# A change to a kernel

A Trainium2 kernel in raw Bass. Each change is traced through the code before it is run; then its result is given, and at the end why.

## The inputs

From the reference program:

~~~python
kernel_name = 'mk_audio_tower_d2_tok_audfeat512_r4_de65a2'
~~~

The reference program's inputs, by name, type and shape:

~~~text
x: float32 [32, 256, 7]
L0_tok_W: float32 [128, 4680]
L0_tok_b: float32 [128]
L0_attn_Wq: float32 [128, 128]
L0_attn_bq: float32 [128]
L0_attn_Wk: float32 [128, 128]
L0_attn_bk: float32 [128]
L0_ffn_Wr: float32 [128, 8]
L0_ffn_br: float32 [8]
L0_ffn_W1: float32 [8, 128, 512]
L0_ffn_b1: float32 [8, 512]
L0_ffn_W2: float32 [8, 512, 128]
L0_ffn_b2: float32 [8, 128]
L1_attn_Wq: float32 [128, 128]
L1_attn_bq: float32 [128]
L1_attn_Wk: float32 [128, 128]
L1_attn_bk: float32 [128]
L1_attn_Wv: float32 [128, 128]
L1_attn_bv: float32 [128]
L1_attn_Wo: float32 [128, 128]
L1_attn_bo: float32 [128]
L1_attn_rel_k: float32 [137, 16]
L1_attn_rel_v: float32 [137, 16]
L1_ffn_gate_w: float32 [64, 128]
L1_ffn_w1: float32 [64, 128, 64]
L1_ffn_w3: float32 [64, 128, 64]
L1_ffn_w2: float32 [64, 64, 128]
L1_ffn_sw1: float32 [128, 128]
L1_ffn_sw3: float32 [128, 128]
L1_ffn_sw2: float32 [128, 128]
~~~

## The kernel

This version passes the check below. Parts that the changes do not touch are left out, as marked.

~~~python
import concourse.bass as bass
from concourse import mybir
from contextlib import ExitStack
import numpy as np
FP32 = mybir.dt.float32
FP32R = mybir.dt.float32r
BF16 = mybir.dt.bfloat16
U32 = mybir.dt.uint32
ALU = mybir.AluOpType
ACT = mybir.ActivationFunctionType
AX = mybir.AxisListType
P = 128
B, T, CIN, D = 32, 256, 7, 128
L = T - 1
ROWS = (P, L - P)
C = CIN + 1
NT = 2 * B
EPS = 1e-5
G = 4
class Bench:
# ... lines 21 to 30 left out
    def sb(self, name, shape, dt=FP32):
        return self.stack.enter_context(self.nc.sbuf_tensor(f"{self.stage}_{name}", shape, dt))
    def ps(self, name, shape, dt=FP32):
        return self.stack.enter_context(self.nc.psum_tensor(f"{self.stage}_{name}", shape, dt))
    def sem(self, name):
        self.sems.append(self.nc.alloc_semaphore(f"{self.stage}_{name}"))
        return self.sems[-1]
class Ahead:
    def __init__(self, bench, tensors):
        self.loaded, self.tensors = bench.sem("loaded"), tensors
        self.sb = {name: bench.sb(name, shape) for name, (shape, _) in tensors.items()}
    def start(self, nc):
        with nc.Block() as block:
            @block.sync
            def _(sp):
                for name, (_, src) in self.tensors.items():
                    sp.dma_start(self.sb[name][:], src).then_inc(self.loaded, 16)
    def wait(self, eng):
        eng.wait_ge(self.loaded, 16 * len(self.tensors))
class Chain:
    def __init__(self, eng, sem, base=0):
        self.eng, self.sem, self.n = eng, sem, base
    def __call__(self, instruction):
        instruction.then_inc(self.sem, 1)
        self.n = self.n + 1
        self.eng.wait_ge(self.sem, self.n)
def outer(nc_eng, out, left, right, n, a, c):
    return nc_eng.tensor_tensor(
        out,
        left.unsqueeze(3).to_broadcast([P, n, a, c]),
        right.unsqueeze(2).to_broadcast([P, n, a, c]),
        ALU.mult)
THREE = ((0, 0), (0, 1), (1, 0))
def rest(engine, out, value, rounded):
    return engine.tensor_tensor(out, value, rounded.bitcast(FP32), ALU.subtract)
class Steps:
    def __init__(self, n, unroll):
        self.passes, self.unroll = n // unroll, unroll
    def run(self, engine, step, ahead):
        for n in range(-ahead, self.unroll):
            step(n // self.unroll, n % self.unroll)
        with engine.Fori(1, self.passes - 1) as i:
            for j in range(self.unroll):
                step(i, j)
        for j in range(self.unroll):
            step(self.passes - 1, j)
    def later(self, i, j, k):
        i, j = i + (j + k) // self.unroll, (j + k) % self.unroll
# ... lines 79 to 89 stand in the diff
        dt_sb = m.sb("dt", [P, 2])
# ... lines 91 to 99 stand in the diff
        r2v = m.sb("r2v", [P, 2, C ** 3])
        q2v = m.sb("q2v", [P, 2, C ** 3])
        r2v_p = [m.sb(f"r2v_{k}", [P, 2, C ** 3], FP32R) for k in "hl"]
        feat = [m.sb(f"feat_{k}", [P, 2, NA, P], FP32R) for k in "hl"]
        feat_low = m.sb("feat_low", [P, 2, 2, P], FP32R)
        w = m.sb("w", [P, NA + 2, C * D])
        w_p = [m.sb(f"w_{k}", [P, NA, C * D], FP32R) for k in "hl"]
# ... lines 107 to 114 stand in the diff
        small_ps = m.ps("small_ps", [P, 512])
        main_ps = [m.ps(f"main_ps{s}", [P, C * D]) for s in range(2)]
        e1_ps = main_ps[0]
        h_ps = small_ps[:, 0:2 * D].rearrange("p (s d) -> p s d", s=2)
        e2_ps = small_ps[:, 2 * D:2 * D + 2 * C * C]
        x_in, w_in, zeroed = m.sem("x_in"), m.sem("w_in"), m.sem("zeroed")
        vec, v_ready, e1_ready = m.sem("vec"), m.sem("v_ready"), m.sem("e1_ready")
        pre_ready, vq_ready, q2_pre_ready = m.sem("pre_ready"), m.sem("vq_ready"), m.sem("q2_pre_ready")
        e2_ready, low_ready, q2_ready = m.sem("e2_ready"), m.sem("low_ready"), m.sem("q2_ready")
        r2v_ready, q2v_ready = m.sem("r2v_ready"), m.sem("q2v_ready")
        r2v_round, r2v_rest = m.sem("r2v_round"), m.sem("r2v_rest")
        acc_ready, sum_ready = m.sem("acc_ready"), m.sem("sum_ready")
        w_round, w_rest = m.sem("w_round"), m.sem("w_rest")
        a3_ready, feat_round, feat_rest = m.sem("a3_ready"), m.sem("feat_round"), m.sem("feat_rest")
        main_ready, prod_ready, inc_ready = m.sem("main_ready"), m.sem("prod_ready"), m.sem("inc_ready")
        h_ready, h_done = m.sem("h_ready"), m.sem("h_done")
# ... lines 131 to 145 stand in the diff
            @block.vector
# ... lines 147 to 156 stand in the diff
                        v[0:n, :, s, 1:C],
                        x1[0:n, s, :].rearrange("p (b c) -> p b c", c=CIN),
                        x0[0:n, s, :].rearrange("p (b c) -> p b c", c=CIN), ALU.subtract)
# ... lines 160 to 196 stand in the diff
                    nc.vector.tensor_tensor(a3[:, s, :], a3_ps[:, s].rearrange("p j c -> p (j c)"), q2v[:, s, :],
                                            ALU.add).then_inc(sum_ready, 1)
                def combine(b, s, first=False):
                    dve.wait_ge(main_ready, 2 * b + s + 1)
                    if not first:
                        dve.wait_ge(inc_ready, 2 * b + s - 1)
                    nc.vector.tensor_tensor(
                        prod[:, s], main_ps[s][:].rearrange("p (c o) -> p c o", c=C),
                        vt[:, bass.ds(2 * b + s, 1), :].rearrange("p n c -> p (n c)").unsqueeze(2)
                        .to_broadcast([P, C, D]), ALU.mult).then_inc(prod_ready, 1)
                    dve.wait_ge(prod_ready, 2 * b + s + 1)
                    if s == 0 and not first:
                        dve.wait_ge(h_ready, b)
                    nc.vector.tensor_reduce(inc[:, s, :], prod[:, s].rearrange("p c o -> p o c"),
                                            AX.X, ALU.add).then_inc(inc_ready, 1)
                def finish(b):
                    dve.wait_ge(h_ready, b + 1)
                    nc.vector.tensor_tensor(h[:, bass.ds(2 * b, 2), :], h_ps,
                                            bias[:].unsqueeze(1).to_broadcast([P, 2, D]),
                                            ALU.add).then_inc(h_done, 1)
                    dve.wait_ge(h_done, b + 1)
                    for s in range(2):
                        nc.vector.bn_stats(stats[:, bass.ds(2 * b + s, 1), :].rearrange("p n k -> p (n k)"),
                                           h[:, bass.ds(2 * b + s, 1), :].rearrange("p n k -> p (n k)"))
                def feat_remainder(b, s):
                    dve.wait_ge(feat_round, 2 * b + s + 1)
# ... lines 223 to 237 stand in the diff
                features(1)
                feat_remainder(0, 1)
                total(1, 0)
                combine(0, 0, first=True)
                total(1, 1)
                feat_remainder(1, 0)
                features(2)
                combine(0, 1, first=True)
                feat_remainder(1, 1)
                total(2, 0)
                combine(1, 0)
                total(2, 1)
# ... lines 250 to 256 stand in the diff
                    combine(b, 0)
                    total(b + 1, 1)
# ... lines 259 to 264 stand in the diff
                combine(B - 2, 0)
                total(B - 1, 1)
                finish(B - 3)
                feat_remainder(B - 1, 0)
                combine(B - 2, 1)
                feat_remainder(B - 1, 1)
                combine(B - 1, 0)
                finish(B - 2)
                combine(B - 1, 1)
                finish(B - 1)
            @block.gpsimd
            def _(pool):
                vt = tile_view(v)
                def outer_q2(b, first=False):
                    pool.wait_ge(q2_ready, b + 1)
                    if not first:
                        pool.wait_ge(sum_ready, 2 * b)
                    outer(nc.gpsimd, q2v[:].rearrange("p n (a c) -> p n a c", c=C), q2[:],
                          vt[:, bass.ds(2 * b, 2), :], 2, C * C, C).then_inc(q2v_ready, 1)
# ... lines 284 to 296 stand in the diff
                    act.wait_ge(r2v_ready, b + 1)
                    nc.scalar.activation(r2v_p[0][:], r2v[:], ACT.Copy).then_inc(r2v_round, 1)
                def evacuate(b, s, first=False):
                    act.wait_ge(a3_ready, 2 * b + s + 1)
                    if not first:
                        act.wait_ge(main_ready, 2 * b - 1 + s)
                        act.wait_ge(feat_rest, 2 * b + s)
# ... lines 304 to 310 stand in the diff
                act.wait_ge(feat_rest, 1)
                evacuate(0, 1, first=True)
                rounded(1)
                evacuate(1, 0)
                rounded(2)
                evacuate(1, 1)
                with nc.scalar.Fori(1, B - 2) as b:
                    evacuate(b + 1, 0)
                    rounded(b + 2)
# ... lines 320 to 337 stand in the diff
                    if not first:
                        pe.wait_ge(feat_rest, 2 * b - 1 + s)
                    to = a3_ps[:, s].rearrange("p j c -> p (j c)")
                    for k in range(2):
                        if s == 1:
                            nc.tensor.matmul(to, after_r[:, P:T], r2v_p[k][:, 0, :], start=(k == 0), stop=False)
                        last = nc.tensor.matmul(to, after_r[:, 0:P], r2v_p[k][:, s, :],
# ... lines 345 to 358 left out
                def main(b, s, half, first=False):
# ... lines 360 to 364 left out
                    for j in range(NA):
                        for fk, wk in THREE:
                            nc.tensor.matmul(main_ps[s][:, cols], feat[fk][:, s, j, :], w_p[wk][:, j, cols],
# ... lines 368 to 373 left out
                def running_sum(b, first=False, ahead=3):
                    pe.wait_ge(q2_ready, b + ahead)
                    pe.wait_ge(inc_ready, 2 * b + 2)
                    if not first:
                        pe.wait_ge(h_done, b)
                    nc.tensor.matmul(h_ps[:, 0, :], upto[:, 0:P], inc[:, 0, :], start=True, stop=True)
                    nc.tensor.matmul(h_ps[:, 1, :], upto[:, P:T], inc[:, 0, :], start=True, stop=False)
# ... lines 381 to 386 stand in the diff
                nc.tensor.matmul(e1[:, :, 1, :], after[:, P:T], v[:, :, 0, :], start=False, stop=False,
# ... lines 388 to 394 stand in the diff
                turn(0, 0, first=True)
                turn(0, 1)
                pe.wait_ge(w_rest, 1)
                level2(1, first=True)
# ... lines 399 to 443 left out
def norm_factors(nc, stats, mean, rstd, stage):
    with Bench(nc, stage) as m:
        spread = m.sb("spread", [P, NT])
        var = m.sb("var", [P, NT])
        vec, var_ready, std_ready = m.sem("vec"), m.sem("var_ready"), m.sem("std_ready")
# ... lines 449 to 451 left out
            def _(dve):
                link = Chain(dve, vec)
                link(nc.vector.tensor_tensor(mean[:], mean_e, mean_o, ALU.add))
                link(nc.vector.tensor_scalar(mean[:], mean[:], 0.5, None, ALU.mult))
                link(nc.vector.tensor_tensor(spread[:], mean_e, mean_o, ALU.subtract))
                link(nc.vector.scalar_tensor_tensor(spread[:], spread[:], 0.25, spread[:],
                                                    ALU.mult, ALU.mult))
                link(nc.vector.tensor_tensor(var[:], m2_e, m2_o, ALU.add))
                link(nc.vector.scalar_tensor_tensor(var[:], var[:], 1.0 / D, spread[:],
                                                    ALU.mult, ALU.add))
                nc.vector.tensor_scalar(var[:], var[:], EPS, None, ALU.add).then_inc(var_ready, 1)
                dve.wait_ge(std_ready, 1)
                nc.vector.reciprocal(rstd[:], var[:])
            @block.scalar
            def _(act):
                act.wait_ge(var_ready, 1)
                nc.scalar.activation(var[:], var[:], ACT.Sqrt).then_inc(std_ready, 1)
# ... lines 469 to 477 left out
def fuzzy_attention(nc, K, h, mean, rstd, stats, wq, bq, wk, bk, behind):
    ident = K["ident"]
    INV = 1.0 / 0.3
    U = 8
    steps = Steps(B, U)
    later, old = steps.later, steps.old
    with Bench(nc, "fuz") as m:
        def ring(name, shape, n=2):
# ... lines 486 to 491 left out
        neg_max, total, inv, rise_by, fall_by = (ring(n, [P, 2]) for n in (
# ... lines 493 to 496 left out
        w_in = m.sem("w_in")
        (x_ready, turned, xT_ready, qk_done, qk_ready, score_done, max_ready, e_ready, inv_ready, by_ready,
         fall_ready, f_ready, fT_done, fT_ready, out_done, h_ready) = (m.sem(n) for n in (
# ... lines 500 to 505 left out
        with nc.Block() as block:
            @block.sync
            def _(sp):
                for dst, src in ((wq_sb, wq), (wk_sb, wk), (bq_sb, bq), (bk_sb, bk)):
                    sp.dma_start(dst[:], src).then_inc(w_in, 16)
                behind(sp)
                sp.wait_ge(w_in, 64)
            @block.vector
            def _(dve):
# ... lines 515 to 527 left out
                def factors(i, j):
# ... lines 529 to 533 left out
                    nc.vector.reciprocal(inv[r][:], total[r][:]).then_inc(inv_ready, 1)
# ... lines 535 to 565 left out
            def _(act):
# ... lines 567 to 577 left out
                def read_turned(i, j):
# ... lines 579 to 582 left out
                    nc.scalar.activation(xT[j % 2][:], turn_ps[:, 0, :], ACT.Copy).then_inc(xT_ready, 1)
# ... lines 584 to 600 left out
                def read_fT(i, j):
# ... lines 602 to 605 left out
                    nc.scalar.activation(fT[r][:], fT_ps[r][:], ACT.Copy).then_inc(fT_ready, 1)
# ... lines 607 to 676 left out
def clear_slots(x_slots, results, zeros, cleared, eng):
    per, again = zeros.shape[1] // D, 4
    n = per * again
    for r in range(0, SLOTS, P * n):
        eng.dma_start(x_slots[r:r + P * n, :].rearrange("(p k n) d -> p k (n d)", p=P, k=again),
                      zeros[:].unsqueeze(1).to_broadcast([P, again, per * D])).then_inc(cleared, 16)
    for y_slots, rows in results:
        eng.dma_start(y_slots[rows:rows + 1, :], zeros[0:1, 0:D]).then_inc(cleared, 16)
def router_logits(nc, K, h, mean, rstd, logits, gate, gate_bias, n_exp, stage):
    ident = K["ident"]
    with Bench(nc, stage) as m:
# ... lines 688 to 693 left out
        w_in, x_ready, turned, xT_ready, logit_done, read = (m.sem(n) for n in (
# ... lines 695 to 698 left out
        with nc.Block() as block:
            @block.sync
            def _(sp):
                sp.dma_start(gate_sb[:], gate).then_inc(w_in, 16)
                if gate_bias is not None:
                    sp.dma_start(bias[:], gate_bias.partition_broadcast(P)).then_inc(w_in, 16)
                sp.wait_ge(w_in, 16 * loads)
# ... lines 706 to 732 left out
            def _(act):
                def step(i, j):
                    g = 2 * i + j
                    act.wait_ge(turned, g + 1)
                    if old(i, j, 2):
                        act.wait_ge(logit_done, g - 1)
                    nc.scalar.activation(xT[j][:], turn_ps[j][:], ACT.Copy).then_inc(xT_ready, 1)
                steps.run(nc.scalar, step, 0)
# ... lines 741 to 766 left out
def route_top1(nc, K, logits, scatter_at, gather_at, tile_expert):
    wide = [P, NT, E0]
    with Bench(nc, "route0") as m:
        best, first, slot = m.sb("best", [P, NT]), m.sb("first", [P, NT]), m.sb("slot", [P, NT])
        work, onehot = m.sb("work", wide), m.sb("onehot", wide)
        onehot_b = m.sb("onehot_b", wide, BF16)
        total = m.sb("total", wide)
# ... lines 774 to 780 left out
        vec, onehot_ready, counted = m.sem("vec"), m.sem("onehot_ready"), m.sem("counted")
        with nc.Block() as block:
            @block.vector
            def _(dve):
# ... lines 785 to 811 left out
                upto, k, flip2 = n_tiles, 1, 0
                while k < E0:
# ... lines 814 to 816 left out
                    upto, flip2, k = nxt, 1 - flip2, 2 * k
# ... lines 818 to 831 left out
            def _(pe):
                pe.wait_ge(onehot_ready, 1)
                nc.tensor.matmul(within_ps[:], K["after_b"][:], onehot_b[:], start=True, stop=True)
                nc.tensor.matmul(total_ps[:], K["ones_b"][:], onehot_b[:], start=True, stop=True)\
                    .then_inc(counted, 1)
def scatter_rows(nc, h, mean, rstd, x_slots, scatter_at, n_to, stage):
    with Bench(nc, stage) as m:
# ... lines 839 to 841 left out
        x_ready, tick_ready = m.sem("x_ready"), m.sem("tick_ready")
        sent = [m.sem(f"sent{j}") for j in range(G)]
        with nc.Block() as block:
            @block.vector
            def _(dve):
                def rows(i, first=False):
                    for j in range(G):
                        if not first:
                            dve.wait_ge(sent[j], 16 * n_to * i)
                        nc.vector.tensor_copy(at[j][:].unsqueeze(2), scatter_at[:, 0:n_to, bass.ds(i * G + j, 1)])
                        normalise(nc, x[j][:], h, mean, rstd, i * G + j).then_inc(x_ready, 1)
                rows(0, first=True)
                with nc.vector.Fori(1, NT // G) as i:
                    rows(i)
            @block.gpsimd
            def _(pool):
                nc.gpsimd.memset(tick[:], 0.0).then_inc(tick_ready, 1)
                pool.wait_ge(tick_ready, 1)
                with nc.gpsimd.Fori(0, NT // G) as i:
                    for j in range(G):
                        pool.wait_ge(tick_ready, i * G + j + 1)
                        pool.wait_ge(x_ready, i * G + j + 1)
                        nc.gpsimd.tensor_tensor(tick[:, 1:2], tick[:, 0:1], tick[:, 0:1], ALU.mult)\
                            .then_inc(tick_ready, 1)
                        for k in range(n_to):
                            nc.gpsimd.indirect_dma_start(
                                x_slots[:], bass.IndirectOffsetOnAxis(ap=at[j][:, k:k + 1], axis=0),
                                x[j][:], None).then_inc(sent[j], 16)
                for j in range(G):
                    pool.wait_ge(sent[j], 16 * n_to * (NT // G))
def gather_rows(nc, h, stats, y_slots, gather_at, weight, n_from, stage):
    with Bench(nc, stage) as m:
# ... lines 874 to 876 left out
        at_ready, h_ready, tick_ready = m.sem("at_ready"), m.sem("h_ready"), m.sem("tick_ready")
        got = [m.sem(f"got{j}") for j in range(2 * G)]
# ... lines 879 to 907 left out
            def _(pool):
                nc.gpsimd.memset(tick[:], 0.0).then_inc(tick_ready, 1)
                pool.wait_ge(tick_ready, 1)
                with nc.gpsimd.Fori(0, NT // W) as i:
                    for j in range(W):
                        pool.wait_ge(tick_ready, i * W + j + 1)
                        pool.wait_ge(at_ready, i * W + j + 1)
                        nc.gpsimd.tensor_tensor(tick[:, 1:2], tick[:, 0:1], tick[:, 0:1], ALU.mult)\
                            .then_inc(tick_ready, 1)
                        for k in range(n_from):
                            nc.gpsimd.indirect_dma_start(
                                y[j][:, k, :], None, y_slots[:],
                                bass.IndirectOffsetOnAxis(ap=at[j][:, k:k + 1], axis=0)).then_inc(got[j], 16)
def experts_top1(nc, K, x_slots, y_slots, tile_expert, loaded):
    ident = K["ident"]
    HC = HID0 // P
    WIDE = HID0 + HC
    with Bench(nc, "exp0") as m:
# ... lines 926 to 935 left out
        x_in = [m.sem(f"x_in{j}") for j in range(4)]
        y_out = [m.sem(f"y_out{j}") for j in range(4)]
        turned, xT_ready, w1_ready, w2_ready, hid_done, hid_a, hid_v, y_done, y_ready = (m.sem(n) for n in (
# ... lines 939 to 941 left out
        with nc.Block() as block:
            @block.sync
            def _(sp):
                def load(n, j):
                    sp.dma_start(x[j][:], x_slots[bass.ds(n * P, P), :]).then_inc(x_in[j], 16)
                def step(i, j):
# ... lines 948 to 952 left out
                    sp.dma_start(y_slots[bass.ds(n * P, P), :], y[j][:]).then_inc(y_out[j], 16)
# ... lines 954 to 958 left out
                loaded.wait(sp)
            def hidden(eng, relu, i, j, k, ready):
                n = 4 * i + j
                eng.wait_ge(hid_done, n + 1)
                eng.wait_ge(w1_ready, n + 1)
                if old(i, j, 2):
                    eng.wait_ge(y_done, n - 1)
# ... lines 966 to 971 left out
            def _(dve):
# ... lines 973 to 1001 left out
                loaded.wait(dve)
                run(nc.vector, step, 3)
            @block.scalar
            def _(act):
                def read_turned(i, j):
# ... lines 1007 to 1010 left out
                    nc.scalar.activation(xT[j % 2][:], turn_ps[j % 2][:, 0:P], ACT.Copy).then_inc(xT_ready, 1)
                def weights(i, j):
# ... lines 1013 to 1016 left out
                    nc.scalar.activation(w2n[j % 2][:], w2_sb[:, bass.ds(ex, 1), :].rearrange("p a n -> p (a n)"),
                                         ACT.Copy).then_inc(w2_ready, 1)
# ... lines 1019 to 1026 left out
                loaded.wait(act)
                run(nc.scalar, step, 2)
            @block.tensor
            def _(pe):
                def turn(i, j):
                    n = 4 * i + j
                    pe.wait_ge(x_in[j], 16 * i + 16)
                    if old(i, j, 2):
                        pe.wait_ge(xT_ready, n - 1)
                    nc.tensor.transpose(turn_ps[j % 2][:, 0:P], x[j][:], ident[:]).then_inc(turned, 1)
# ... lines 1037 to 1068 left out
H, HD, MAX_REL = 8, 16, 68
HALF = 8
BQ = 2 * HALF
NBLK = T // BQ
GB = 4
NGRP = NBLK // GB
REACH = MAX_REL - 1
# ... lines 1076 to 1092 left out
def relative_attention(nc, K, h, mean, rstd, stats, o_rows, q_rows, weights):
    SCALE = 1.0 / float(D) ** 0.5
    ident = K["ident"]
    with Bench(nc, "rel") as m:
# ... lines 1097 to 1141 left out
        with nc.Block() as block:
# ... lines 1143 to 1293 left out
            def _(act):
                def read_x(b):
                    act.wait_ge(xT_done, b + 1)
                    nc.scalar.activation(xT[:], pa[:, 0, :], ACT.Copy).then_inc(xT_ready, 1)
# ... lines 1298 to 1312 left out
                def round_keys(b, g):
# ... lines 1314 to 1316 left out
                    nc.scalar.activation(k_grp_p[g % 2][0][:], k_grp[g % 2][:], ACT.Copy).then_inc(kh_ready, 1)
                def read_eT(b, g):
                    act.wait_ge(t_done, NGRP * b + g + 1)
                    nc.scalar.activation(eT[:, 0:2], t_ps[:, 0:2], ACT.Copy).then_inc(eT_a, 1)
# ... lines 1321 to 1351 left out
            def _(pool):
                wide = [P, 2 * NBLK, H, HALF]
                def queries(b, r, k):
                    wide = [P, 2 * NBLK, H, HALF]
                    pool.wait_ge(ql_ready, b + 1)
                    nc.gpsimd.tensor_tensor(
                        q_head[r][k][:],
                        q_p[k][:].bitcast(FP32).rearrange("p (n i) -> p n i", i=HALF).unsqueeze(2).to_broadcast(wide),
                        mask16[:].unsqueeze(1).unsqueeze(3).to_broadcast(wide), ALU.mult).then_inc(qh_ready, 1)
# ... lines 1361 to 1385 left out
            def _(dve):
# ... lines 1387 to 1389 left out
                def q_remainder(b):
                    dve.wait_ge(q_ready, b + 1)
                    rest(nc.vector, q_p[1][:], qT[:], q_p[0][:]).then_inc(ql_ready, 1)
                def positions(b, r):
                    wide = [P, 2 * NBLK, H, HALF]
                    dve.wait_ge(q_in, 16 * HALF * (b + 1))
                    nc.vector.tensor_tensor(
                        q_pos[r][:], q_rep[:].rearrange("p h (n i) -> p n h i", i=HALF),
                        mask16[:].unsqueeze(1).unsqueeze(1).to_broadcast(wide), ALU.mult).then_inc(qp_ready, 1)
                def keys_remainder(b, g):
                    dve.wait_ge(kh_ready, NGRP * b + g + 1)
                    rest(nc.vector, k_grp_p[g % 2][1][:], k_grp[g % 2][:], k_grp_p[g % 2][0][:]).then_inc(kl_ready, 1)
# ... lines 1402 to 1488 left out
def choose_and_send(nc, K, h, shift, rstd, x_slots, gather_at, weight, gate_w):
    ident = K["ident"]
    CT = 512 // E1N
    N = NT // CT
    wide, small = [P, CT, E1N], [P, TOPK1, CT]
    steps = Steps(N, 2)
    later, old = steps.later, steps.old
    with Bench(nc, "send") as m:
# ... lines 1497 to 1503 left out
        first = m.sb("first", small, BF16)
        both = [m.sb(f"both{j}", wide, BF16) for j in range(2)]
        before = m.sb("before", [P, E1N])
# ... lines 1507 to 1514 left out
        (w_in, vec, x_ready, turned, xT_ready, logit_done, logit_read, both_ready, sig_ready,
         count_done, at_ready, tick_ready) = (
            m.sem(n) for n in (
                "w_in vec x_ready turned xT_ready logit_done logit_read both_ready sig_ready "
                "count_done at_ready tick_ready").split())
        sent = [m.sem(f"sent{j}") for j in range(2)]
        PER_CHUNK = 16 * TOPK1 * CT
        LINKS_A, LINKS_B = 14, 18
        with nc.Block() as block:
            @block.sync
            def _(sp):
                sp.dma_start(gate_sb[:], gate_w).then_inc(w_in, 16)
                sp.wait_ge(w_in, 16)
            @block.vector
            def _(dve):
                def choose(i, j):
# ... lines 1531 to 1548 left out
                    nc.vector.tensor_tensor(both[j][:], mask[:], K["real"][:, bass.ds(c * CT, CT)].unsqueeze(2)
                                            .to_broadcast(wide), ALU.mult).then_inc(both_ready, 1)
# ... lines 1551 to 1611 left out
            def _(act):
# ... lines 1613 to 1628 left out
                def read_logits(i, j):
# ... lines 1630 to 1633 left out
                    nc.scalar.activation(logits[:], logit_ps[:], ACT.Copy).then_inc(logit_read, 1)
# ... lines 1635 to 1684 left out
def experts_top2(nc, K, x_slots, y_slots, w13, w2):
    ident = K["ident"]
    RT = 2 * CAP // P
    N = E1N // 2
    U = 4
    steps = Steps(N, U)
    later, old, run = steps.later, steps.old, steps.run
    with Bench(nc, "exp1") as m:
# ... lines 1693 to 1701 left out
        x_in = [m.sem(f"x_in{j}") for j in range(U)]
        y_out = [m.sem(f"y_out{j}") for j in range(U)]
        turned, xT_ready, up_done, gate_ready, half_ready, hid_ready, y_done, y_ready = (
            m.sem(n) for n in "turned xT_ready up_done gate_ready half_ready hid_ready y_done y_ready".split())
        with nc.Block() as block:
            @block.sync
            def _(sp):
                def load(i, j):
                    n = U * i + j
                    sp.dma_start(x[j][:], x_slots[bass.ds(n * 2 * CAP, 2 * CAP), :].rearrange("(t p) d -> p t d", p=P))\
                        .then_inc(x_in[j], 16)
                    sp.dma_start(wu[j][:], w13[bass.ds(n * 2 * D, 2 * D), :].rearrange("(e p) k -> p e k", p=P))\
                        .then_inc(x_in[j], 16)
                    sp.dma_start(wd[j][:], w2[bass.ds(n * 2 * HID1, 2 * HID1), :]).then_inc(x_in[j], 16)
# ... lines 1716 to 1729 left out
            def _(pe):
                def turn(i, j):
                    n = U * i + j
                    pe.wait_ge(x_in[j], 48 * i + 48)
# ... lines 1734 to 1772 left out
            def _(act):
                def read_turned(i, j):
# ... lines 1775 to 1778 left out
                    nc.scalar.activation(xT[j % 2][:], turn_ps[j % 2][:], ACT.Copy).then_inc(xT_ready, 1)
# ... lines 1780 to 1819 left out
def gather_and_share(nc, K, h, shift, rstd, y_slots, gather_at, weight, sw1, sw3, sw2, out):
    ident = K["ident"]
# ... lines 1822 to 1824 left out
    with Bench(nc, "final") as m:
# ... lines 1826 to 1832 left out
        turn_ps, p1, p3, py = ([m.ps(f"{n}{j}", [P, G, P]) for j in range(2)] for n in ("turn_ps", "p1", "p3", "py"))
        (w_in, x_ready, turned, xT_ready, up_done, gate_ready, half_ready, hid_ready, y_done, at_ready, tick_ready,
         first_added, shared_added, h_ready, stored) = (m.sem(n) for n in (
             "w_in x_ready turned xT_ready up_done gate_ready half_ready hid_ready y_done at_ready tick_ready "
             "first_added shared_added h_ready stored").split())
        got = [m.sem(f"got{j}") for j in range(2)]
        with nc.Block() as block:
            @block.sync
            def _(sp):
                def step(i, j):
                    g = 2 * i + j
                    sp.wait_ge(h_ready, g + 1)
                    for s in range(2):
                        sp.dma_start(out[bass.ds(2 * g, 2), s * P:s * P + ROWS[s], :].rearrange("b p d -> p b d"),
                                     h[0:ROWS[s], bass.ds(g * G, G), :]
                                     .rearrange("p (b s) d -> p b s d", s=2)[:, :, s, :]).then_inc(stored, 16)
                for dst, src in ((sw1_sb, sw1), (sw3_sb, sw3), (sw2_sb, sw2)):
                    sp.dma_start(dst[:], src).then_inc(w_in, 16)
                steps.run(nc.sync, step, 0)
                sp.wait_ge(w_in, 48)
                sp.wait_ge(stored, 32 * (NT // G))
            @block.gpsimd
            def _(pool):
                def step(i, j):
                    g = 2 * i + j
                    pool.wait_ge(tick_ready, g + 1)
                    pool.wait_ge(at_ready, g + 1)
                    nc.gpsimd.tensor_tensor(tick[:], tick[:], tick[:], ALU.mult).then_inc(tick_ready, 1)
                    for t in range(G):
                        for k in range(TOPK1):
                            nc.gpsimd.indirect_dma_start(
                                y[j][:, t, k, :], None, y_slots[:],
                                bass.IndirectOffsetOnAxis(ap=at[j][:, k, t:t + 1], axis=0)).then_inc(got[j], 16)
                nc.gpsimd.memset(tick[:], 0.0).then_inc(tick_ready, 1)
                steps.run(nc.gpsimd, step, 0)
            @block.scalar
            def _(act):
# ... lines 1870 to 1876 left out
                def read_turned(i, j):
# ... lines 1878 to 1881 left out
                    nc.scalar.activation(xT[j][:], turn_ps[j][:], ACT.Copy).then_inc(xT_ready, 1)
# ... lines 1883 to 1898 left out
            def _(dve):
                def indices(i, j):
                    nc.vector.tensor_copy(at[j][:], gather_at[:, :, bass.ds((2 * i + j) * G, G)]).then_inc(at_ready, 1)
# ... lines 1902 to 1908 left out
                def finish(i, j):
# ... lines 1910 to 1913 left out
                    flat = "p g d -> p (g d)"
                    nc.vector.tensor_tensor(hid[:], gate[:], p1[j][:].rearrange(flat), ALU.mult).then_inc(half_ready, 1)
                    dve.wait_ge(half_ready, g + 1)
                    nc.vector.tensor_tensor(hid[:], hid[:], p3[j][:].rearrange(flat), ALU.mult).then_inc(hid_ready, 1)
# ... lines 1918 to 1934 left out
            def _(pe):
# ... lines 1936 to 1959 left out
                def step(i, j):
                    if later(i, j, 0):
                        up(i, j)
                    if later(i, j, 1):
                        turn(*later(i, j, 1))
                    if later(i, j, 0):
# ... lines 1966 to 1987 stand in the diff
        def _(sp):
            sp.wait_ge(cleared, 16 * CLEARS)
LOWS = C * C + C + 1
def shape_tables():
    f = np.float32
    p, col = np.arange(P)[:, None], np.arange(T)[None, :]
    after = (col > p).astype(f)
    real = np.ones((P, NT), f)
    real[ROWS[1]:, 1::2] = 0
# ... lines 1997 to 2000 left out
    inc = {
# ... lines 2002 to 2020 left out
def layouts(a):
    W, NLOW = a["L0_tok_W"], C + C * C + C ** 3
    def level(lo, hi):
        return W[:, lo:hi].reshape(D, (hi - lo) // C, C).transpose(1, 2, 0).reshape(-1, C * D)
    twice = np.tile(np.concatenate([level(C + C * C, NLOW), level(C, C + C * C), level(0, C)]), (2, 1))
    w_low = np.zeros((2 * P, C * D), np.float32)
# ... lines 2027 to 2034 left out
    far_keys[:, :T - BQ - REACH] = np.tile(rel_k[0], H)[:, None]
    far_keys[:, T + REACH:] = np.tile(rel_k[2 * MAX_REL], H)[:, None]
# ... lines 2037 to 2071 left out
        to, back = q.sb("to", [P, 1, NT], U32), q.sb("back", [P, 1, NT], U32)
# ... lines 2073 to 2087 left out
            def _(dve):
                nc.vector.scalar_tensor_tensor(shift[:], mean[:], -1.0, rstd[:], ALU.mult, ALU.mult)
# ... lines 2090 to 2092 left out
def build(nc, t, w, out):
    in_bf16 = ("after_b", "ones_b")
# ... lines 2095 to 2098 left out
    q_rows = [nc.dram_tensor(f"q_rows{r}", (P, T), FP32, kind="Internal").ap() for r in range(2)]
    with Bench(nc, "all") as m:
        h = m.sb("h", [P, NT, D])
        stats, mean, rstd = m.sb("stats", [P, NT, 6]), m.sb("mean", [P, NT]), m.sb("rstd", [P, NT])
        cleared = m.sem("cleared")
# ... lines 2104 to 2111 stand in the diff
            norm_factors(nc, stats, mean, rstd, "norm1")
            await_cleared(nc, cleared)
        with Bench(nc, "attn") as attn:
            weights = attention_weights(attn, w)
            moe0(nc, K, h, mean, rstd, stats, x_slots, y0_slots, w, weights)
            norm_factors(nc, stats, mean, rstd, "norm2")
            relative_attention(nc, K, h, mean, rstd, stats, o_rows, q_rows, weights)
        norm_factors(nc, stats, mean, rstd, "norm3")
        moe1(nc, K, h, mean, rstd, x_slots, y1_slots, w, out)
def kernel(**inputs):
# ... lines 2122 to 2128 left out
        return nc.dram_tensor(name, a.shape, mybir.dt.from_np(a.dtype), kind="ExternalInput").ap()
    tables = {n: dram(f"table_{n}", a) for n, a in shape_tables().items()}
# ... lines 2131 to 2135 left out
~~~

## The check

Each version is built for the chip and then run in the instruction-level simulator with its race detector on. The run must end, and the outputs must be finite and agree with the reference within bounds. A version can fail by a data race, a semaphore race, a deadlock, NaN or inf, wrong values, a read of memory that it has not written, or a refusal by the build. The simulator fills memory that was never written with NaN and refuses most reads of bytes that still belong to an earlier tile.

## Change 1, to the kernel above

~~~diff
--- before.py
+++ after.py
@@ -79,11 +79,15 @@
         return None if isinstance(i, int) and not 0 <= i < self.passes else (i, j)
     def old(self, i, j, k):
         return not isinstance(i, int) or self.unroll * i + j >= k
-def signature_tokens(nc, K, h, stats, x_t, step_time, w_main, w_low, tok_b):
+def signature_tokens(nc, K, h, stats, x_t, step_time, w_main, w_low, tok_b, consts):
     NA = C ** 3 // P
     LOW = C ** 2 + C + 1
     TURN = P // 4
+    EVEN = ROWS[1] // 16 * 16
+    PARTS = ((0, 0, P), (1, 0, EVEN), (1, EVEN, ROWS[1]))
+    XS = 16 * (2 * len(PARTS) + 1)
     after, upto, ident = K["after"], K["upto"], K["ident"]
+    early, late, narrow, c_in = consts
     with Bench(nc, "tok") as m:
         x0 = m.sb("x0", [P, 2, B * CIN])
         x1 = m.sb("x1", [P, 2, B * CIN])
@@ -91,9 +95,9 @@
         v = m.sb("v", [P, B, 2, C])
         v_r, v_q = m.sb("v_r", [P, B, 2, C]), m.sb("v_q", [P, B, 2, C])
         g1 = m.sb("g1", [P, B, 2, C])
-        g1v = m.sb("g1v", [P, NT, C, C])
-        r2_pre = m.sb("r2_pre", [P, NT, C, C])
-        q2_pre = m.sb("q2_pre", [P, NT, C, C])
+        g1v = m.sb("g1v", [P, 2, C, C])
+        r2_pre = m.sb("r2_pre", [P, 2, C, C])
+        q2_pre = m.sb("q2_pre", [P, 2, C, C])
         low = m.sb("low", [P, 2, P + TURN])
         low2 = low[:, :, 0:2 * LOW].rearrange("p s (k f) -> p s k f", k=2)
         q2 = m.sb("q2", [P, 2, C * C])
@@ -107,8 +111,8 @@
         w_low_h, w_low_p = (m.sb(f"w_low_{k}", [P, 2, C * D], FP32R) for k in "hp")
         after_r = m.sb("after_r", [P, T], FP32R)
         bias = m.sb("bias", [P, D])
-        a3 = w[:, 2, :].rearrange("p (s f) -> p s f", s=2)
-        prod = w[:, 0:2, :].rearrange("p s (c o) -> p s c o", c=C)
+        a3 = m.sb("a3", [P, 2, C ** 3])
+        prod = m.sb("prod", [P, 2, C, D])
         inc = m.sb("inc", [P, 2, D])
         a3_ps = m.ps("a3_ps", [P, 2, NA, P])
         low_ps = m.ps("low_ps", [P, 2, 2, P])
@@ -131,15 +135,16 @@
         with nc.Block() as block:
             @block.sync
             def _(sp):
-                sp.dma_start(x0[:, 0, :], x_t[0:P, :]).then_inc(x_in, 16)
-                sp.dma_start(x1[:, 0, :], x_t[1:P + 1, :]).then_inc(x_in, 16)
-                sp.dma_start(x0[0:ROWS[1], 1, :], x_t[P:L, :]).then_inc(x_in, 16)
-                sp.dma_start(x1[0:ROWS[1], 1, :], x_t[P + 1:T, :]).then_inc(x_in, 16)
+                for s, lo, hi in PARTS:
+                    sp.dma_start(x0[lo:hi, s, :], x_t[s * P + lo:s * P + hi, :]).then_inc(x_in, 16)
+                    sp.dma_start(x1[lo:hi, s, :], x_t[s * P + lo + 1:s * P + hi + 1, :]).then_inc(x_in, 16)
                 sp.dma_start(dt_sb[:], step_time).then_inc(x_in, 16)
+                early(sp)
                 for j in range(NA):
                     sp.dma_start(w[:, j, :], w_main[j * P:(j + 1) * P, :]).then_inc(w_in, 16)
                 sp.dma_start(w[:, NA:NA + 2, :], w_low.rearrange("(k p) c -> p k c", p=P)).then_inc(w_in, 16)
                 sp.dma_start(bias[:], tok_b.partition_broadcast(P)).then_inc(w_in, 16)
+                late(sp)
                 sp.wait_ge(w_in, 16 * (NA + 2))
             def tile_view(t):
                 return t[:].rearrange("p b s c -> p (b s) c")
@@ -147,10 +152,9 @@
             def _(dve):
                 link = Chain(dve, vec)
                 link(nc.vector.memset(v[:], 0.0))
-                nc.vector.tensor_copy(after_r[:], after[:])
                 link(nc.vector.memset(low[:], 0.0))
                 nc.vector.memset(low2[:, :, :, LOW - 1:LOW], 1.0)
-                dve.wait_ge(x_in, 16 * 5)
+                dve.wait_ge(x_in, XS)
                 for s in range(2):
                     n = ROWS[s]
                     nc.vector.tensor_tensor(
@@ -160,37 +164,46 @@
                     link(nc.vector.tensor_copy(v[:, :, s, 0:1],
                                                dt_sb[:, s:s + 1].unsqueeze(1).to_broadcast([P, B, 1])))
                 nc.vector.memset(q2[:], 0.0).then_inc(v_ready, 1)
+                dve.wait_ge(c_in, 16 * EARLY)
+                nc.vector.tensor_copy(after_r[:], after[:])
                 e1 = e1_ps[:, 0:NT * C].rearrange("p (b s c) -> p b s c", b=B, s=2)
                 dve.wait_ge(e1_ready, 1)
                 link(nc.vector.scalar_tensor_tensor(g1[:], v[:], 0.5, e1, ALU.mult, ALU.add))
-                for div, scale, v_s in ((4.0, 1.0 / 6.0, v_q), (3.0, 0.5, v_r)):
+                vt, g1t = tile_view(v), tile_view(g1)
+                def products(b):
+                    outer(nc.vector, g1v[:], g1t[:, bass.ds(2 * b, 2), :], vt[:, bass.ds(2 * b, 2), :], 2, C, C)
+                    outer(nc.vector, r2_pre[:], tile_view(v_r)[:, bass.ds(2 * b, 2), :], vt[:, bass.ds(2 * b, 2), :],
+                          2, C, C).then_inc(pre_ready, 1)
+                for div, scale, v_s in ((3.0, 0.5, v_r), (4.0, 1.0 / 6.0, v_q)):
                     link(nc.vector.scalar_tensor_tensor(v_s[:], v[:], 1.0 / div, e1, ALU.mult, ALU.add))
                     last = nc.vector.tensor_scalar(v_s[:], v_s[:], scale, None, ALU.mult)
                     if v_s is v_q:
                         last.then_inc(vq_ready, 1)
                     else:
                         link(last)
-                link(outer(nc.vector, g1v[:], tile_view(g1), tile_view(v), NT, C, C))
-                link(outer(nc.vector, r2_pre[:], tile_view(v_r), tile_view(v), NT, C, C))
-                nc.vector.memset(inc[:], 0.0).then_inc(pre_ready, 1)
-                vt, g1t = tile_view(v), tile_view(g1)
+                        products(0)
+                nc.vector.memset(inc[:], 0.0)
                 def twice(ap, n):
                     return ap.unsqueeze(2).to_broadcast([P, 2, 2, n])
-                def features(b, first=False):
+                def features(b, first=False, final=False):
                     dve.wait_ge(e2_ready, b + 1)
+                    dve.wait_ge(pre_ready, b + 1)
                     e2 = e2_ps.rearrange("p (s k) -> p s k", s=2)
                     flat = "p n a c -> p n (a c)"
                     nc.vector.tensor_tensor(low2[:, :, :, 0:C * C], twice(e2, C * C),
-                                            twice(r2_pre[:, bass.ds(2 * b, 2)].rearrange(flat), C * C), ALU.add)
+                                            twice(r2_pre[:].rearrange(flat), C * C), ALU.add)
                     nc.vector.tensor_copy(low2[:, :, :, C * C:C * C + C], twice(g1t[:, bass.ds(2 * b, 2), :], C))\
                         .then_inc(low_ready, 1)
                     if not first:
                         dve.wait_ge(q2v_ready, b)
-                    nc.vector.scalar_tensor_tensor(q2[:], e2, 0.5, q2_pre[:, bass.ds(2 * b, 2)].rearrange(flat),
+                    dve.wait_ge(q2_pre_ready, b + 1)
+                    nc.vector.scalar_tensor_tensor(q2[:], e2, 0.5, q2_pre[:].rearrange(flat),
                                                    ALU.mult, ALU.add).then_inc(q2_ready, 1)
                     dve.wait_ge(low_ready, b + 1)
                     outer(nc.vector, r2v[:].rearrange("p n (a c) -> p n a c", c=C), low[:, :, 0:C * C],
                           vt[:, bass.ds(2 * b, 2), :], 2, C * C, C).then_inc(r2v_ready, 1)
+                    if not final:
+                        products(b + 1)
                 def total(b, s):
                     dve.wait_ge(acc_ready, 2 * b + s + 1)
                     dve.wait_ge(q2v_ready, b + 1)
@@ -223,15 +236,16 @@
                     rest(nc.vector, feat[1][:, s], a3_ps[:, s], feat[0][:, s])
                     rest(nc.vector, feat_low[0:LOW, s, 1, :], low_ps[0:LOW, s, 1, :],
                          feat_low[0:LOW, s, 1, :]).then_inc(feat_rest, 1)
+                features(0, first=True)
                 dve.wait_ge(w_in, 16 * (NA + 2))
-                dve.wait_ge(w_round, 1)
-                rest(nc.vector, w_p[1][:], w[:, 0:NA, :], w_p[0][:])
+                for j in range(NA):
+                    dve.wait_ge(w_round, j + 1)
+                    rest(nc.vector, w_p[1][:, j, :], w[:, j, :], w_p[0][:, j, :])
+                dve.wait_ge(w_round, NA + 1)
                 for k in range(2):
                     last = nc.vector.scalar_tensor_tensor(w_low_p[:, k, :], w_low_h[:, k, :].bitcast(FP32),
                                                           K["low_part"][:, k:k + 1], w[:, NA + k, :], ALU.mult, ALU.add)
                 last.then_inc(w_rest, 1)
-                dve.wait_ge(q2_pre_ready, 1)
-                features(0, first=True)
                 total(0, 0)
                 total(0, 1)
                 feat_remainder(0, 0)
@@ -250,7 +264,7 @@
                 finish(0)
                 feat_remainder(2, 0)
                 features(3)
-                with nc.vector.Fori(2, B - 2) as b:
+                with nc.vector.Fori(2, B - 3) as b:
                     combine(b - 1, 1)
                     feat_remainder(b, 1)
                     total(b + 1, 0)
@@ -259,6 +273,14 @@
                     finish(b - 1)
                     feat_remainder(b + 1, 0)
                     features(b + 2)
+                combine(B - 4, 1)
+                feat_remainder(B - 3, 1)
+                total(B - 2, 0)
+                combine(B - 3, 0)
+                total(B - 2, 1)
+                finish(B - 4)
+                feat_remainder(B - 2, 0)
+                features(B - 1, final=True)
                 combine(B - 3, 1)
                 feat_remainder(B - 2, 1)
                 total(B - 1, 0)
@@ -284,13 +306,21 @@
                 def r2v_remainder(b):
                     pool.wait_ge(r2v_round, b + 1)
                     rest(nc.gpsimd, r2v_p[1][:], r2v[:], r2v_p[0][:]).then_inc(r2v_rest, 1)
+                def q2_product(b):
+                    outer(nc.gpsimd, q2_pre[:], tile_view(v_q)[:, bass.ds(2 * b, 2), :], vt[:, bass.ds(2 * b, 2), :],
+                          2, C, C).then_inc(q2_pre_ready, 1)
+                def batch(b, first=False, final=False):
+                    pool.wait_ge(q2_ready, b + 1)
+                    if not final:
+                        q2_product(b + 1)
+                    r2v_remainder(b)
+                    outer_q2(b, first)
                 pool.wait_ge(vq_ready, 1)
-                outer(nc.gpsimd, q2_pre[:], tile_view(v_q), vt, NT, C, C).then_inc(q2_pre_ready, 1)
-                outer_q2(0, first=True)
-                r2v_remainder(0)
-                with nc.gpsimd.Fori(1, B) as b:
-                    r2v_remainder(b)
-                    outer_q2(b)
+                q2_product(0)
+                batch(0, first=True)
+                with nc.gpsimd.Fori(1, B - 1) as b:
+                    batch(b)
+                batch(B - 1, final=True)
             @block.scalar
             def _(act):
                 def rounded(b):
@@ -304,7 +334,8 @@
                     nc.scalar.activation(feat[0][:, s], a3_ps[:, s], ACT.Copy)
                     nc.scalar.activation(feat_low[:, s], low_ps[:, s], ACT.Copy).then_inc(feat_round, 1)
                 act.wait_ge(w_in, 16 * (NA + 2))
-                nc.scalar.activation(w_p[0][:], w[:, 0:NA, :], ACT.Copy)
+                for j in range(NA):
+                    nc.scalar.activation(w_p[0][:, j, :], w[:, j, :], ACT.Copy).then_inc(w_round, 1)
                 nc.scalar.activation(w_low_h[:], w[:, NA:NA + 2, :], ACT.Copy).then_inc(w_round, 1)
                 rounded(0)
                 evacuate(0, 0, first=True)
@@ -320,18 +351,18 @@
                     evacuate(b + 1, 1)
                 evacuate(B - 1, 0)
                 evacuate(B - 1, 1)
+                narrow(act)
             @block.tensor
             def _(pe):
                 def level2(b, first=False):
                     if not first:
                         pe.wait_ge(h_done, b - 2)
+                    pe.wait_ge(pre_ready, b + 1)
                     gv = g1v[:].rearrange("p n a c -> p n (a c)")
-                    nc.tensor.matmul(e2_ps[:, 0:64], after[:, 0:P], gv[:, bass.ds(2 * b, 1), :],
-                                     start=True, stop=True)
-                    nc.tensor.matmul(e2_ps[:, 64:128], after[:, P:T], gv[:, bass.ds(2 * b, 1), :],
-                                     start=True, stop=False)
-                    nc.tensor.matmul(e2_ps[:, 64:128], after[:, 0:P], gv[:, bass.ds(2 * b + 1, 1), :],
-                                     start=False, stop=True).then_inc(e2_ready, 1)
+                    nc.tensor.matmul(e2_ps[:, 0:64], after[:, 0:P], gv[:, 0, :], start=True, stop=True)
+                    nc.tensor.matmul(e2_ps[:, 64:128], after[:, P:T], gv[:, 0, :], start=True, stop=False)
+                    nc.tensor.matmul(e2_ps[:, 64:128], after[:, 0:P], gv[:, 1, :], start=False, stop=True)\
+                        .then_inc(e2_ready, 1)
                 def accumulate(b, s, first=False):
                     if s == 0:
                         pe.wait_ge(r2v_rest, b + 1)
@@ -381,6 +412,7 @@
                     nc.tensor.matmul(h_ps[:, 1, :], upto[:, 0:P], inc[:, 1, :], start=False,
                                      stop=True).then_inc(h_ready, 1)
                 pe.wait_ge(v_ready, 1)
+                pe.wait_ge(c_in, 16 * EARLY)
                 e1 = e1_ps[:, 0:NT * C].rearrange("p (b s c) -> p b s c", b=B, s=2)
                 nc.tensor.matmul(e1[:, :, 0, :], after[:, 0:P], v[:, :, 0, :], start=True, stop=False,
                                  skip_group_check=True)
@@ -388,7 +420,6 @@
                                  skip_group_check=True)
                 nc.tensor.matmul(e1[:, :, 1, :], after[:, 0:P], v[:, :, 1, :], start=False,
                                  stop=True, skip_group_check=True).then_inc(e1_ready, 1)
-                pe.wait_ge(pre_ready, 1)
                 level2(0, first=True)
                 accumulate(0, 0, first=True)
                 accumulate(0, 1, first=True)
@@ -1966,22 +1997,27 @@
                         down(i, j)
                 pe.wait_ge(w_in, 48)
                 steps.run(nc.tensor, step, 1)
-def load_constants(nc, K, tables, in_bf16, zeros):
-    with Bench(nc, "const") as m:
-        const_in = m.sem("const_in")
-        wide = {n: m.sb(f"wide_{n}", list(K[n].shape)) for n in in_bf16}
-        with nc.Block() as block:
-            @block.sync
-            def _(sp):
-                for name in K:
-                    sp.dma_start((wide.get(name) or K[name])[:], tables[name]).then_inc(const_in, 16)
-                sp.wait_ge(const_in, 16 * len(K))
-            @block.vector
-            def _(dve):
-                nc.vector.memset(zeros[:], 0.0)
-                dve.wait_ge(const_in, 16 * len(K))
-                for name in in_bf16:
-                    nc.vector.tensor_copy(K[name][:], wide[name][:])
+EARLY_NAMES = ("after", "upto", "ident", "low_part")
+EARLY = len(EARLY_NAMES)
+def constant_loads(nc, bench, K, tables, in_bf16):
+    wide = {n: bench.sb(f"wide_{n}", list(K[n].shape)) for n in in_bf16}
+    early_in, late_in = bench.sem("early_in"), bench.sem("late_in")
+    others = [n for n in K if n not in EARLY_NAMES]
+    def load(names, loaded):
+        def issue(eng):
+            for name in names:
+                eng.dma_start((wide.get(name) or K[name])[:], tables[name]).then_inc(loaded, 16)
+        return issue
+    def narrow(act):
+        act.wait_ge(late_in, 16 * len(others))
+        for name in in_bf16:
+            nc.scalar.activation(K[name][:], wide[name][:], ACT.Copy)
+    return load(EARLY_NAMES, early_in), load(others, late_in), narrow, early_in
+def clear_zeros(nc, zeros):
+    with nc.Block() as block:
+        @block.vector
+        def _(dve):
+            nc.vector.memset(zeros[:], 0.0)
 def await_cleared(nc, cleared):
     with nc.Block() as block:
         @block.sync
@@ -2104,8 +2140,9 @@
         K = {n: m.sb(f"k_{n}", list(a.shape), BF16 if n in in_bf16 else FP32) for n, a in t.items()}
         with Bench(nc, "early") as early:
             zeros = early.sb("zeros", [P, 4 * D])
-            load_constants(nc, K, t, in_bf16, zeros)
-            signature_tokens(nc, K, h, stats, w["x_t"], w["step_time"], w["w_main"], w["w_low"], w["tok_b"])
+            clear_zeros(nc, zeros)
+            consts = constant_loads(nc, early, K, t, in_bf16)
+            signature_tokens(nc, K, h, stats, w["x_t"], w["step_time"], w["w_main"], w["w_low"], w["tok_b"], consts)
             norm_factors(nc, stats, mean, rstd, "norm0")
             fuzzy_attention(nc, K, h, mean, rstd, stats, w["fuz_wq"], w["fuz_bq"], w["fuz_wk"], w["fuz_bk"],
                             lambda sp: clear_slots(x_slots, [(y0_slots, SLOTS0), (y1_slots, SLOTS1)], zeros, cleared, sp))
~~~

### Trace

1. The diff, hunk by hunk.
   - Signature: new `consts`; `PARTS` splits the x loads into six, and `XS` = 16*7 = 112.
   - `g1v`, `r2_pre`, `q2_pre` shrink from NT = 64 tiles to 2.
   - `a3` and `prod` stop aliasing `w` and become separate tensors.
   - SP: x loads by part, then `early(sp)` and `late(sp)` around the weight loads.
   - DVE: `after_r` copy moved behind a `c_in` wait; `products(b)` per batch; v_r before v_q; `pre_ready` becomes a counter; `features` gains waits and `final`.
   - DVE: `features(0)` precedes weight rounding; weights are rounded per j; loop bound B-3 with one trip peeled.
   - Pool: `q2_product`, `batch`, loop 1..B-2, last batch peeled.
   - ACT: `w_round` reaches NA+1; `narrow(act)` at the end.
   - PE: `level2` waits `pre_ready`, `b + 1`, and reads `gv[:, 0/1, :]`; `c_in` wait before e1.
   - `load_constants` is replaced by `constant_loads` and `clear_zeros`; the build call is adapted.

2. x loads. ROWS[1] = 127, EVEN = 112. Parts are (0,0..128), (1,0..112), (1,112..127). The x1 sources are rows 1..128, 129..240 and 241..255, all below T = 256. Destinations cover 0..126 for s = 1, exactly what `x1[0:n, s, :]` reads. Six loads plus `dt_sb` make seven increments of 16, which is 112. DVE waits for the full count, and the Trainium skill's DMA page says only the full count means landed.

3. Constants. Who writes `after`, `upto`, `ident`, `low_part` before first use? Four loads raise `early_in` to 64; PE runs `pe.wait_ge(c_in, 16 * EARLY)` before its e1 matmuls, and DVE waits the same before `tensor_copy(after_r...)` and before `low_part`. The removed block also narrowed `after_b` and `ones_b`; `narrow` does this on ACT after `late_in` reaches its full count, by the end of the tok block. Their visible readers are in `route_top1`, several blocks later. Other late tables, such as `K["real"]`, also have their visible readers later. `wide` lives in `early`, which outlives tok. `zeros` is written in its own earlier block, before the fuz-stage DMAs. `after_r` is read by PE only after `r2v_rest` 1, which follows `r2v_ready` 1 from a later DVE instruction. Closed.

4. Space. Three tensors drop from 16 KiB to 512 B each per partition. `a3` adds 4 KiB, `prod` 8 KiB, and `wide` is small. The stage shrinks. The PSUM allocation is unchanged: a3_ps 2 banks, low 1, small 1, main 4.

5. First products on DVE. `g1` is linked, and v_r's two steps are linked, before `products(0)`. That call sits in the else branch, so it runs once, and raises `pre_ready` to 1. PE can now run `level2(0)` while DVE still reads e1 for v_q. Is this a bank conflict? e1 occupies the first bank of `main_ps[0]`; `level2(0)` writes `small_ps`, another bank. The first possible write back into main_ps[0] follows `pe.wait_ge(w_rest, 1)`, and `w_rest` is incremented by DVE long after the linked v_q read of e1. Closed.

6. Reuse of `g1v`. `products(b+1)` overwrites it in `features(b)`, after `dve.wait_ge(e2_ready, b + 1)`; that increment is on the last matmul reading `g1v` for batch b, and matmuls complete in program order. Conversely PE reads batch b after `pre_ready` b+1, carried by the r2_pre outer behind the g1v outer on a strict FIFO engine. For b = 0: pre_ready 1, e2_ready 1, products(1) gives pre_ready 2, level2(1) proceeds. Middle b = 15: level2(15) needs 16, supplied in features(14). Last: level2(31) needs 32, supplied in features(30). Exact.

7. Reuse of `r2_pre`. Its reader is the low2 add; the following copy increments `low_ready`, and DVE waits `low_ready` b+1 before the r2v outer and the products. Its write is covered by `dve.wait_ge(pre_ready, b + 1)`, and the skill's Vector page says a same-engine read after write is not safe by itself. Both directions close.

8. Reuse of `q2_pre`. Pool writes batch b+1 after `pool.wait_ge(q2_ready, b + 1)`, incremented by the only reader for batch b. DVE reads after `q2_pre_ready` b+1. v_q is complete at `vq_ready` 1. Pool instructions read v_q, v, q2 and r2v, all DVE products, plus ACT's rounded value; none reads what another Pool core just wrote, so the core-to-core warning does not bite.

9. Does Pool order make a cycle? `batch(0)`: q2_ready 1 from `features(0)`, q2_product(1), then `r2v_round` 1. ACT gives that after `w_in` and weight rounding, with no DVE dependence beyond `r2v_ready` 1. Then outer_q2(0) gives q2v_ready 1, which total(0,0) awaits. `features(0)` needs only e2_ready 1, pre_ready 1 and q2_pre_ready 1. Middle: features(b+1) needs q2_pre_ready b+2, issued immediately after q2_ready b+1, and q2v_ready b+1, as before. The order remainder then outer is the order of the old loop. Closed.

10. Does the new PE wait make a cycle? For b ≥ 3, `level2(b)` already waits h_done b-2, from finish(b-3), which DVE issues after features(b-1); so pre_ready b+1 is implied. For b = 2, features(1) needs level2(1), q2v_ready 1 and the preceding total(0,*) and feat_remainder(0,0). These rest on accumulate(0,*), turn(0,0) and ACT's evacuate(0,0), all before level2(2). For b = 1, features(0) now precedes the weight work. The rest of PE's order is left out, but no new wait reaches forward. The e2 write of level2(b) also follows features(b-1)'s e2 reads.

11. Weights. ACT increments `w_round` four times, then once for the low rows: 5 = NA+1. DVE waits 1..4 for each `w_p[1][:, j, :]` and 5 before `w_low_h`. `w_rest` still covers everything. `w` is no longer overwritten by a3 and prod, so those hazards disappear. The new a3 and prod slices have the old shapes ([P,512] and [P,8,128]) and each is written by `total` or `combine` before its visible reads.

12. Loop edges. DVE Fori(2, 29) runs b = 2..28, features 4..30. The peeled trip is b = 29: combine(28,1), feat_remainder(29,1), total(30,0), combine(29,0), total(30,1), finish(28), feat_remainder(30,0), features(31, final). This matches the body. Pool Fori(1, 31) runs 1..30, producing q2_product 2..31; batch(31) makes none. No index reaches tile 64.

13. `inc` memset lost its increment. Is it ordered with the first tensor_reduce? Later DVE instructions raise `low_ready`, which DVE awaits; FIFO completion covers the memset. PE reads `inc` only after `inc_ready`. `low` reuse: features(1) waits e2_ready 2, and level2(1) follows turn(0,*) on PE.

14. Weighing: no fault is found. The riskiest new access is DVE's overwrite of the single `g1v` while PE may be reading; `dve.wait_ge(e2_ready, b + 1)` closes it. Residual risk lies in left-out PE lines and the Bench exit. The forecast is that the version passes.

Verdict before the run: it passes the check (chance of passing: 86 in 100).

### Result

The version passed the check. It also gave the right result on a Trainium2 chip.

## Why change 1 passed

A near version failed with a semaphore race:

~~~text
SemaphoreRace: SP (I-85) increments semaphore 101:early_const_in from 64 to 80 and is not ordered after DVE (I-115)'s wait for it >= 64, which can be met by SP (I-75) (incremented it to 16), SP (I-76) (incremented it to 32), SP (I-77) (incremented it to 48), SP (I-78) (incremented it to 64) and also by SP (I-76) (incremented it to 32), SP (I-77) (incremented it to 48), SP (I-78) (incremented it to 64) and this update: on hardware the wait may pass after either.
~~~

From that version to this one (the hunks that bear on the fault; one other is left out):

~~~diff
--- before.py
+++ after.py
@@ -2000,21 +2000,23 @@
 EARLY_NAMES = ("after", "upto", "ident", "low_part")
 EARLY = len(EARLY_NAMES)
-def constant_loads(nc, bench, K, tables, in_bf16, const_in):
+def constant_loads(nc, bench, K, tables, in_bf16):
     wide = {n: bench.sb(f"wide_{n}", list(K[n].shape)) for n in in_bf16}
-    def load(names):
+    early_in, late_in = bench.sem("early_in"), bench.sem("late_in")
+    others = [n for n in K if n not in EARLY_NAMES]
+    def load(names, loaded):
         def issue(eng):
             for name in names:
-                eng.dma_start((wide.get(name) or K[name])[:], tables[name]).then_inc(const_in, 16)
+                eng.dma_start((wide.get(name) or K[name])[:], tables[name]).then_inc(loaded, 16)
         return issue
     def narrow(act):
-        act.wait_ge(const_in, 16 * len(K))
+        act.wait_ge(late_in, 16 * len(others))
         for name in in_bf16:
             nc.scalar.activation(K[name][:], wide[name][:], ACT.Copy)
-    return load(EARLY_NAMES), load([n for n in K if n not in EARLY_NAMES]), narrow, const_in
-def clear_zeros(nc, zeros, zeroed):
+    return load(EARLY_NAMES, early_in), load(others, late_in), narrow, early_in
+def clear_zeros(nc, zeros):
     with nc.Block() as block:
         @block.vector
         def _(dve):
-            nc.vector.memset(zeros[:], 0.0).then_inc(zeroed, 1)
+            nc.vector.memset(zeros[:], 0.0)
 def await_cleared(nc, cleared):
     with nc.Block() as block:
@@ -2139,7 +2141,6 @@
         with Bench(nc, "early") as early:
             zeros = early.sb("zeros", [P, 4 * D])
-            const_in, zeroed = early.sem("const_in"), early.sem("zeroed")
-            clear_zeros(nc, zeros, zeroed)
-            consts = constant_loads(nc, early, K, t, in_bf16, const_in)
+            clear_zeros(nc, zeros)
+            consts = constant_loads(nc, early, K, t, in_bf16)
             signature_tokens(nc, K, h, stats, w["x_t"], w["step_time"], w["w_main"], w["w_low"], w["tok_b"], consts)
             norm_factors(nc, stats, mean, rstd, "norm0")
~~~

The place most exposed is the split of the constant loads. SP issues four early tables, then six loads on `w_in`, then the late tables, and nothing makes SP wait between them. PE and DVE go ahead on `wait_ge(c_in, 16 * EARLY)`, which is 64.

The near version gave early and late loads one semaphore, `const_in`. Its message names SP I-75 to I-78 raising it to 64 and SP I-85 raising it to 80. DVE I-115's wait for 64 could be met by I-76, I-77, I-78 and I-85, with I-75 absent. Such an increment must be ordered after the wait or after the increments that the wait counted, and I-85 is ordered after neither. The Trainium skill's DMA page gives the chip's reason: completion is not FIFO per issuing engine, and two DMAs in flight on one semaphore can fill each other's count.

Here `return load(EARLY_NAMES, early_in), load(others, late_in), narrow, early_in` gives each group its own semaphore. Four loads of 16 are all that can raise `early_in`, so 64 means all four landed. `narrow` waits for the whole of `late_in`.

The single-batch buffers hold too: `products(b + 1)` follows `dve.wait_ge(e2_ready, b + 1)`, and `q2_product(b + 1)` follows `pool.wait_ge(q2_ready, b + 1)`.

The trace in hindsight. The forecast was right. Step 3 decided it in part: it matched four loads to the 64 in `early_in` and gave `late_in` its own full count, but never asked whether a late load could meet the early wait, the danger the near run shows. Steps 6 to 8 closed the shrunken buffers with the right counts. Step 4's "`wide` is small", step 3's account of the late tables' readers and step 10's remaining PE order rest partly on left-out lines. The pass in the simulator settles the doubts about space, Bench exit and unseen PE order for the check; the right result on the chip is a separate observation.

To carry over. When a block of DMA loads is split so that consumers wait for only the first group, check that any later load that raises the same semaphore is ordered after that partial wait or after the increments it counts, or give each group its own semaphore and wait for its full count.
